# Two-layer GNN kernel: initial credits on the hand-back semaphores, with the wait thresholds restated across all five engines

A Trainium2 kernel in raw Bass, reviewed for correctness before it was run.

## The reference

~~~python
import numpy as np
import jax
import jax.numpy as jnp
def _softmax(x, axis=-1):
    return jax.nn.softmax(x, axis=axis)
def _gelu(x):
    return jax.nn.gelu(x, approximate=True)
def _silu(x):
    return jax.nn.silu(x)
def _sigmoid(x):
    return jax.nn.sigmoid(x)
def _layernorm(x, axis=-1, eps=1e-05):
    m = jnp.mean(x, axis=axis, keepdims=True)
    v = jnp.var(x, axis=axis, keepdims=True)
    return (x - m) / jnp.sqrt(v + eps)
def _scatter_add(tgt, idx, src, axis=0):
    return tgt.at[idx].add(src)
def _segment_sum(src, seg, n):
    return jax.ops.segment_sum(src, seg, n)
kernel_name = 'mk_gnn_preln_d2_gnn_r8_0fe3b5'
def setup_inputs(seed: int=0):
    np.random.seed(seed)
    _w = jnp.asarray
    def _rec_inputs():
        import jax
        import jax.numpy as jnp
        _gk = jax.random.key(seed)
        x = -0.0005121 + 1.001 * jax.random.normal(jax.random.fold_in(_gk, 1), (6250, 64), jnp.float32)
        src = jax.random.randint(jax.random.fold_in(_gk, 2), (200000,), 0, 6250, jnp.int32)
        dst = jnp.minimum((6250 * jax.random.uniform(jax.random.fold_in(_gk, 3), (200000,)) ** 2.0).astype(jnp.int32), 49999)
        _o = jnp.argsort(dst, stable=True)
        src = src[_o]
        dst = dst[_o]
        edge_attr_64 = -2.25437e-05 + 0.999858 * jax.random.normal(jax.random.fold_in(_gk, 12), (200000, 64), jnp.float32)
        edge_weight = jax.random.uniform(jax.random.fold_in(_gk, 13), (200000,), jnp.float32, 0.0, 1)
        return (x, src, dst, edge_attr_64, edge_weight)
    x, src, dst, edge_attr_64, edge_weight = _rec_inputs()
    def _L0_gnn_setup():
        import jax, jax.numpy as jnp
        import numpy as np
        N_NODES = 6250
        N_EDGES = 100000
        D_IN = 64
        D_OUT = 64
        key = jax.random.key(seed)
        k_x, k_src, k_dst, k_w, k_b = jax.random.split(key, 5)
        x = jax.random.normal(k_x, (N_NODES, D_IN), dtype=jnp.float32)
        edge_src = jax.random.randint(k_src, (N_EDGES,), 0, N_NODES, dtype=jnp.int64)
        edge_dst = jax.random.randint(k_dst, (N_EDGES,), 0, N_NODES, dtype=jnp.int64)
        edge_w = jnp.ones((N_EDGES,), dtype=jnp.float32)
        W = jax.random.normal(k_w, (D_IN, D_OUT), dtype=jnp.float32) * (1.0 / np.sqrt(D_IN))
        b = jax.random.normal(k_b, (D_OUT,), dtype=jnp.float32) * 0.01
        return {'x': x, 'edge_src': edge_src, 'edge_dst': edge_dst, 'edge_w': edge_w, 'W': W, 'b': b}
    _L0_gnn_all = _L0_gnn_setup()
    _L0_gnn_in = {k: v for k, v in _L0_gnn_all.items() if k in ('W', 'b')}
    del _L0_gnn_all
    def _L1_gnn_setup():
        import jax, jax.numpy as jnp
        import numpy as np
        N_NODES = 12500
        N_EDGES = 125000
        D_NODE = 64
        D_EDGE = 64
        key = jax.random.key(seed)
        ks = jax.random.split(key, 8)
        node_features = jax.random.normal(ks[0], (N_NODES, D_NODE), dtype=jnp.float32)
        edge_features = jax.random.normal(ks[1], (N_EDGES, D_EDGE), dtype=jnp.float32)
        src = jax.random.randint(ks[2], (N_EDGES,), 0, N_NODES)
        tgt = jax.random.randint(ks[3], (N_EDGES,), 0, N_NODES)
        fan_msg = D_NODE + D_EDGE
        W_msg = jax.random.uniform(ks[4], (fan_msg, D_NODE), dtype=jnp.float32, minval=-1.0 / np.sqrt(fan_msg), maxval=1.0 / np.sqrt(fan_msg))
        b_msg = jnp.zeros((D_NODE,), dtype=jnp.float32)
        W_upd = jax.random.uniform(ks[5], (D_NODE, D_NODE), dtype=jnp.float32, minval=-1.0 / np.sqrt(D_NODE), maxval=1.0 / np.sqrt(D_NODE))
        b_upd = jnp.zeros((D_NODE,), dtype=jnp.float32)
        eps = jnp.zeros((1,), dtype=jnp.float32)
        return {'node_features': node_features, 'edge_features': edge_features, 'W_msg': W_msg, 'b_msg': b_msg, 'W_upd': W_upd, 'b_upd': b_upd, 'eps': eps, 'src': src, 'tgt': tgt}
    _L1_gnn_all = _L1_gnn_setup()
    _L1_gnn_in = {k: v for k, v in _L1_gnn_all.items() if k in ('W_msg', 'b_msg', 'W_upd', 'b_upd', 'eps')}
    del _L1_gnn_all
    return {'x': x, 'src': src, 'dst': dst, 'edge_attr_64': edge_attr_64, 'edge_weight': edge_weight, 'L0_gnn_W': _L0_gnn_in['W'], 'L0_gnn_b': _L0_gnn_in['b'], 'L1_gnn_W_msg': _L1_gnn_in['W_msg'], 'L1_gnn_b_msg': _L1_gnn_in['b_msg'], 'L1_gnn_W_upd': _L1_gnn_in['W_upd'], 'L1_gnn_b_upd': _L1_gnn_in['b_upd'], 'L1_gnn_eps': _L1_gnn_in['eps']}
def reference(x, src, dst, edge_attr_64, edge_weight, L0_gnn_W, L0_gnn_b, L1_gnn_W_msg, L1_gnn_b_msg, L1_gnn_W_upd, L1_gnn_b_upd, L1_gnn_eps):
    import jax
    import jax.numpy as jnp
    def _L0_gnn_ref(x, edge_src, edge_dst, edge_w, W, b):
        import jax, jax.numpy as jnp
        import numpy as np
        N_NODES = 6250
        N_EDGES = 100000
        D_IN = 64
        D_OUT = 64
        h = x @ W + b
        msgs = edge_w[:, None] * h[edge_src]
        agg = jax.ops.segment_sum(msgs, edge_dst, num_segments=N_NODES)
        deg = jax.ops.segment_sum(edge_w, edge_dst, num_segments=N_NODES)
        agg = agg / (deg[:, None] + 1e-06)
        return jax.nn.relu(agg)
    def _L1_gnn_ref(node_features, edge_features, W_msg, b_msg, W_upd, b_upd, eps, src, tgt):
        import jax, jax.numpy as jnp
        import numpy as np
        N_NODES = 12500
        N_EDGES = 125000
        D_NODE = 64
        D_EDGE = 64
        src_feats = node_features[src]
        msg_in = jnp.concatenate([src_feats, edge_features], axis=-1)
        messages = jax.nn.gelu(msg_in @ W_msg + b_msg)
        agg = jax.ops.segment_sum(messages, tgt, num_segments=node_features.shape[0])
        h = (1.0 + eps) * node_features + agg
        out = jax.nn.gelu(h @ W_upd + b_upd)
        return out
    h = jnp.maximum(_layernorm(x, axis=-1), 0.0)
    x = x + _L0_gnn_ref(h, src, dst, edge_weight, L0_gnn_W, L0_gnn_b)
    h = jnp.maximum(_layernorm(x, axis=-1), 0.0)
    x = x + _L1_gnn_ref(h, edge_attr_64, L1_gnn_W_msg, L1_gnn_b_msg, L1_gnn_W_upd, L1_gnn_b_upd, L1_gnn_eps, src, dst)
    return x
_drawn_inputs = setup_inputs
def setup_inputs(seed=0):
    import zlib
    import numpy as np
    out = dict(_drawn_inputs(seed))
    spreads = {'L1_gnn_b_msg': (0.0, 0.1), 'L1_gnn_b_upd': (0.0, 0.382)}
    factors = {'edge_weight': 3.58, 'L0_gnn_b': 8.0}
    for name, (base, spread) in spreads.items():
        noise = np.random.default_rng([zlib.crc32(name.encode()), seed]).standard_normal(out[name].shape)
        drawn = base * np.exp(spread * noise) if base else spread * noise
        out[name] = jnp.asarray(drawn.astype(out[name].dtype))
    for name, factor in factors.items():
        out[name] = (out[name] * factor).astype(out[name].dtype)
    return out
~~~

## The kernel before

This version passed the check below.

~~~python
import concourse.bass as bass
from concourse import mybir
from contextlib import ExitStack
def two_layer_gnn(
    nc: bass.Bass,
    x: bass.AP,
    src: bass.AP,
    dst: bass.AP,
    edge_attr: bass.AP,
    edge_weight: bass.AP,
    W0: bass.AP,
    b0: bass.AP,
    W_msg: bass.AP,
    b_msg: bass.AP,
    W_upd: bass.AP,
    b_upd: bass.AP,
    eps: bass.AP,
    out: bass.AP,
):
    fp32 = mybir.dt.float32
    i32 = mybir.dt.int32
    u32 = mybir.dt.uint32
    ALU = mybir.AluOpType
    ACT = mybir.ActivationFunctionType
    AX = mybir.AxisListType
    N, D = x.shape
    E = src.shape[0]
    P = 128
    PN = 125
    KN = 5
    CHUNK = PN * KN
    NC = N // CHUNK
    assert NC * CHUNK == N
    J = 8
    G = P * J
    SLOTS = 4
    NG = -(-E // G)
    NG = -(-NG // SLOTS) * SLOTS
    BODIES = NG // SLOTS
    LAST = NG - 1
    assert (NG - 1) * G < E <= NG * G
    TWICE = NG * G - E
    assert TWICE % J == 0
    WIN = 128
    MAXW = -(-N // WIN)
    DA = D + 1
    HALF = (P, NG - P)
    LN_EPS = 1e-5
    DEG_EPS = 1e-6
    h0_table = nc.dram_tensor("h0_table", (N, D), fp32, kind="Internal").ap()
    p1_table = nc.dram_tensor("p1_table", (N, D), fp32, kind="Internal").ap()
    x_view = x.rearrange("(c p k) d -> c p (k d)", p=PN, k=KN)
    out_view = out.rearrange("(c p k) d -> c p (k d)", p=PN, k=KN)
    h0_view = h0_table.rearrange("(c p k) d -> c p (k d)", p=PN, k=KN)
    p1_view = p1_table.rearrange("(c p k) d -> c p (k d)", p=PN, k=KN)
    ctx = ExitStack()
    with ctx:
        def sb(name, shape, dt=fp32):
            return ctx.enter_context(nc.sbuf_tensor(name, shape, dt))
        def pb(name, shape, dt=fp32):
            return ctx.enter_context(nc.psum_tensor(name, shape, dt))
        def sem(name):
            return ctx.enter_context(nc.semaphore(name))
        ident = sb("ident", [P, P])
        iota_i = sb("iota_i", [P, WIN], i32)
        iota = sb("iota", [P, WIN])
        ones_row = sb("ones_row", [1, P])
        W0_sb = sb("W0_sb", [DA, D])
        W1a_sb = sb("W1a_sb", [DA, D])
        W1b_sb = sb("W1b_sb", [P, P])
        Wu_sb = sb("Wu_sb", [DA, D])
        eps_sb = sb("eps_sb", [D, 1])
        scale1 = sb("scale1", [D, 1])
        raw = sb("raw", [P, 2, G], i32)
        raw_f = sb("raw_f", [P, 2, G])
        src_tab = sb("src_tab", [P, NG * J], i32)
        dw_tab = sb("dw_tab", [P, NG, 2, J])
        stat = sb("stat", [P, 2, 4])
        stat_i = sb("stat_i", [P, 2, 1], i32)
        row_f = sb("row_f", [1, 3, NG])
        zero_row = sb("zero_row", [1, NG])
        row_i = sb("row_i", [1, NG, 4], i32)
        base_bc = sb("base_bc", [P, NG])
        x_sb = sb("x_sb", [PN, NC, KN * D])
        sums0 = sb("sums0", [DA, N + WIN])
        sums1 = sb("sums1", [DA, N + WIN])
        ln_c = sb("ln_c", [PN, KN * D])
        ln_s = sb("ln_s", [PN, KN * D])
        ln_h = sb("ln_h", [PN, KN * D])
        ln_m = sb("ln_m", [PN, 6, KN])
        hT = sb("hT", [DA, KN * PN])
        t_out = sb("t_out", [PN, KN * D])
        stage = sb("stage", [DA, KN * PN])
        idx = sb("idx", [P, SLOTS, J], i32)
        rows = sb("rows", [P, SLOTS, J, DA])
        ea = sb("ea", [P, SLOTS, J * D])
        eT = sb("eT", [P, J // 2 * P])
        pre = sb("pre", [P, J * D])
        msg = sb("msg", [P, J * D])
        dw = sb("dw", [P, 2, J])
        onehot = sb("onehot", [P, J, WIN])
        tick = sb("tick", [1, 1])
        psA = pb("psA", [P, 512])
        psB = pb("psB", [P, 512])
        psC = pb("psC", [P, 2, 512])
        psW = pb("psW", [DA, WIN])
        psT = pb("psT", [P, J // 2 * P])
        psM = pb("psM", [P, J * D])
        s_w = sem("weights_loaded")
        s_x = sem("x_loaded")
        s_raw = sem("edge_array_loaded")
        s_raw_used = sem("edge_array_converted")
        s_const = sem("constants_ready")
        s_identf = sem("identity_step")
        s_passed = sem("waits_passed")
        s_meta = sem("meta_step")
        s_dvm = sem("edge_table_step")
        s_tr = sem("edge_table_transposed")
        s_trc = sem("edge_table_copied")
        s_stat_t = sem("stats_transposed")
        s_base_ps = sem("base_broadcast")
        s_tables = sem("edge_tables_ready")
        s_ln = [sem("ln0_step"), sem("ln1_step")]
        s_var = [sem("variance0_ready"), sem("variance1_ready")]
        s_std = [sem("std0_ready"), sem("std1_ready")]
        s_h = [sem("h0_ready"), sem("h1_ready")]
        s_ht = [sem("h0_transposed"), sem("h1_transposed")]
        s_htc = [sem("h0_T_copied"), sem("h1_T_copied")]
        s_seed = sem("sums1_seeded")
        s_tab = [sem("table0_multiplied"), sem("table1_multiplied")]
        s_tabc = [sem("table0_copied"), sem("table1_copied")]
        s_tabw = [sem("table0_written"), sem("table1_written")]
        s_agg_t = sem("sums0_transposed")
        s_stage = sem("sums_staged")
        s_idx = [sem(f"idx_ready{s}") for s in range(SLOTS)]
        s_gat = [sem(f"gathered{s}") for s in range(SLOTS)]
        s_used = [sem(f"rows_used{s}") for s in range(SLOTS)]
        s_ea = [sem(f"edge_attr_loaded{s}") for s in range(SLOTS)]
        s_dw = [sem("dw0_ready"), sem("dw1_ready")]
        s_oh = [sem("onehot0_ready"), sem("onehot1_ready")]
        s_win = [sem("window0_summed"), sem("window1_summed")]
        s_acc = [sem("window0_added"), sem("window1_added")]
        s_et = sem("edge_attr_transposed")
        s_etc = sem("edge_attr_T_copied")
        s_em = sem("edge_attr_multiplied")
        s_pre = sem("message_sum_ready")
        s_msg = sem("message_ready")
        s_zero = sem("sums0_zeroed")
        s_fin_mm = sem("update_multiplied")
        s_fin_g = sem("update_gelu")
        s_fin = sem("update_added")
        s_out = sem("out_written")
        block = ctx.enter_context(nc.Block())
        def apart(engine):
            engine.sem_inc(s_passed, 1)
        EDGE_ARRAYS = (dst, src, edge_weight)
        @block.sync
        def _(sp):
            sp.dma_start(W0_sb[0:D, :], W0).then_inc(s_w, 16)
            sp.dma_start(W0_sb[D:DA, :], b0.rearrange("(a n) -> a n", a=1)).then_inc(s_w, 16)
            sp.dma_start(W1a_sb[0:D, :], W_msg[0:D, :]).then_inc(s_w, 16)
            sp.dma_start(W1a_sb[D:DA, :], b_msg.rearrange("(a n) -> a n", a=1)).then_inc(s_w, 16)
            sp.wait_ge(s_const, 1)
            for h in range(2):
                sp.dma_start(W1b_sb[h * D:(h + 1) * D, h * D:(h + 1) * D], W_msg[D:2 * D, :]).then_inc(s_w, 16)
            sp.dma_start(Wu_sb[0:D, :], W_upd).then_inc(s_w, 16)
            sp.dma_start(Wu_sb[D:DA, :], b_upd.rearrange("(a n) -> a n", a=1)).then_inc(s_w, 16)
            sp.dma_start(eps_sb[:, :], eps.rearrange("(a n) -> a n", a=1).to_broadcast([D, 1])).then_inc(s_w, 16)
            sp.dma_start(x_sb[:, :, :], x_view.rearrange("c p f -> p c f")).then_inc(s_x, 16)
            for n, a in enumerate(EDGE_ARRAYS):
                if n == 1:
                    sp.wait_ge(s_raw_used, 1)
                if n == 2:
                    sp.wait_ge(s_tr, 4)
                to = raw if a is not edge_weight else raw_f
                sp.dma_start(to[:, 0, :], a[0:P * G].rearrange("(r e) -> r e", e=G)).then_inc(s_raw, 16)
                sp.dma_start(to[0:HALF[1] - 1, 1, :],
                             a[P * G:LAST * G].rearrange("(r e) -> r e", e=G)).then_inc(s_raw, 16)
                sp.dma_start(to[HALF[1] - 1:HALF[1], 1, :],
                             a[E - G:E].rearrange("(r e) -> r e", e=G)).then_inc(s_raw, 16)
            with sp.Fori(0, NC) as c:
                sp.wait_ge(s_tabc[0], c + 1)
                sp.dma_start(h0_view[bass.ds(c, 1), :, :].rearrange("a p f -> (a p) f"),
                             t_out[:, :]).then_inc(s_tabw[0], 16)
            def load_ea(g, s):
                at = g * G if not (isinstance(g, int) and g == LAST) else E - G
                v = edge_attr[bass.ds(at, G), :].rearrange("(p j) d -> p (j d)", j=J)
                sp.dma_start(ea[:, s, :], v).then_inc(s_ea[s], 16)
            for s in range(SLOTS):
                load_ea(s, s)
            with sp.Fori(0, NC) as c:
                sp.wait_ge(s_tabc[1], c + 1)
                sp.dma_start(p1_view[bass.ds(c, 1), :, :].rearrange("a p f -> (a p) f"),
                             t_out[:, :]).then_inc(s_tabw[1], 16)
            with sp.Fori(0, BODIES - 2) as b:
                for s in range(SLOTS):
                    sp.wait_ge(s_et, b * SLOTS + (s + 1))
                    load_ea((b + 1) * SLOTS + s, s)
            for s in range(SLOTS):
                sp.wait_ge(s_et, (BODIES - 2) * SLOTS + s + 1)
                load_ea((BODIES - 1) * SLOTS + s, s)
            with sp.Fori(0, NC) as c:
                sp.wait_ge(s_fin, c + 1)
                sp.dma_start(out_view[bass.ds(c, 1), :, :].rearrange("a p f -> (a p) f"),
                             t_out[:, :]).then_inc(s_out, 16)
            sp.wait_ge(s_out, NC * 16)
        @block.gpsimd
        def _(pool):
            nc.gpsimd.memset(W1b_sb[:, :], 0.0).then_inc(s_const, 1)
            nc.gpsimd.memset(ident[:, :], 0.0).then_inc(s_identf, 1)
            pool.wait_ge(s_identf, 1)
            nc.gpsimd.affine_select(out=ident[:, :], in_=ident[:, :], compare_op=ALU.not_equal, fill=1.0,
                                    base=0, pattern=[[-1, P]], channel_multiplier=1).then_inc(s_const, 1)
            nc.gpsimd.iota(iota_i[:, :], pattern=[[1, WIN]], base=0, channel_multiplier=0).then_inc(s_const, 1)
            nc.gpsimd.memset(ones_row[:, :], 1.0).then_inc(s_const, 1)
            nc.gpsimd.memset(rows[:, :, :, D:DA], 1.0).then_inc(s_const, 1)
            nc.gpsimd.memset(sums0[:, :], 0.0).then_inc(s_zero, 1)
            pool.wait_ge(s_zero, 1)
            nc.gpsimd.memset(sums1[D:DA, :], 1.0).then_inc(s_zero, 1)
            pool.wait_ge(s_zero, 2)
            nc.gpsimd.memset(sums1[0:D, N:N + WIN], 0.0).then_inc(s_zero, 1)
            nc.gpsimd.memset(hT[D:DA, :], 1.0).then_inc(s_zero, 1)
            for layer, table in ((0, h0_table), (1, p1_table)):
                pool.wait_ge(s_tabw[layer], 16 * NC)
                with pool.Fori(0, BODIES) as b:
                    for s in range(SLOTS):
                        pool.wait_ge(s_idx[s], layer * BODIES + b + 1)
                        pool.wait_ge(s_used[s], layer * BODIES + b)
                        apart(pool)
                        for j in range(J):
                            nc.gpsimd.indirect_dma_start(
                                out=rows[:, s, j, 0:D], out_offset=None, in_=table[:, :],
                                in_offset=bass.IndirectOffsetOnAxis(ap=idx[:, s, j:j + 1].bitcast(u32), axis=0),
                            ).then_inc(s_gat[s], 16)
        @block.scalar
        def _(act):
            def copy_idx(g, s):
                nc.scalar.copy(idx[:, s, :], src_tab[:, bass.ds(g * J, J)]).then_inc(s_idx[s], 1)
            def std(layer, c):
                act.wait_ge(s_var[layer], c + 1)
                nc.scalar.activation(ln_m[:, 3, :], ln_m[:, 2, :], ACT.Sqrt).then_inc(s_std[layer], 1)
            def table_chunk(layer, c):
                act.wait_ge(s_ht[layer], c + 1)
                nc.scalar.copy(hT[0:D, 0:4 * PN], psA[0:D, 0:4 * PN])
                nc.scalar.copy(hT[0:D, 4 * PN:5 * PN], psB[0:D, 0:PN]).then_inc(s_htc[layer], 1)
                if layer == 1:
                    act.wait_ge(s_htc[layer], c + 1)
                    for k in range(KN):
                        seed = nc.scalar.activation(
                            sums1[0:D, bass.ds(c * CHUNK, CHUNK)].rearrange("f (p k) -> f k p", k=KN)[:, k, :],
                            hT[0:D, k * PN:(k + 1) * PN], ACT.Copy, scale=scale1[:, 0:1])
                    seed.then_inc(s_seed, 1)
                act.wait_ge(s_tab[layer], c + 1)
                act.wait_ge(s_tabw[layer], 16 * c)
                nc.scalar.copy(t_out[:, :], psC[0:PN, 0, 0:KN * D]).then_inc(s_tabc[layer], 1)
            act.wait_ge(s_zero, 4)
            with act.Fori(0, NC) as c:
                std(0, c)
                table_chunk(0, c)
            act.wait_ge(s_tables, 1)
            for s in range(SLOTS):
                copy_idx(s, s)
            with act.Fori(0, BODIES - 1) as b:
                for s in range(SLOTS):
                    act.wait_ge(s_gat[s], (b + 1) * (16 * J))
                    copy_idx((b + 1) * SLOTS + s, s)
            for s in range(SLOTS):
                act.wait_ge(s_gat[s], BODIES * 16 * J)
                copy_idx(s, s)
            with act.Fori(0, NC) as c:
                std(1, c)
                table_chunk(1, c)
            def message(b, s):
                act.wait_ge(s_et, b * SLOTS + (s + 1))
                nc.scalar.copy(eT[:, :], psT[:, :]).then_inc(s_etc, 1)
                act.wait_ge(s_pre, b * SLOTS + (s + 1))
                act.wait_ge(s_used[(s - 1) % SLOTS], BODIES + b + (0 if s == 0 else 1))
                nc.scalar.activation(msg[:, :], pre[:, :], ACT.Gelu_apprx_tanh).then_inc(s_msg, 1)
            with act.Fori(0, BODIES - 1) as b:
                for s in range(SLOTS):
                    message(b, s)
                    copy_idx((b + 1) * SLOTS + s, s)
            for s in range(SLOTS):
                message(BODIES - 1, s)
            with act.Fori(0, NC) as c:
                act.wait_ge(s_fin_mm, c + 1)
                nc.scalar.activation(ln_h[:, :], psC[0:PN, 0, 0:KN * D], ACT.Gelu_apprx_tanh).then_inc(s_fin_g, 1)
        @block.tensor
        def _(pe):
            pe.wait_ge(s_const, 5)
            pe.wait_ge(s_w, 16 * 9)
            n = 0
            for a in range(3):
                for half in range(2):
                    r = HALF[half]
                    pe.wait_ge(s_raw_used, a + 1)
                    if n:
                        pe.wait_ge(s_trc, n)
                    for j in range(J):
                        v = raw_f[0:r, half, :].rearrange("r (p j) -> r j p", j=J)
                        last = nc.tensor.transpose(psC[:, j // 4, (j % 4) * P:(j % 4) * P + r],
                                                   v[:, j, :], ident[0:r, 0:r])
                    last.then_inc(s_tr, 1)
                    n += 1
                if a == 0:
                    pe.wait_ge(s_meta, 1)
                    for half in range(2):
                        r = HALF[half]
                        for q in range(2):
                            last = nc.tensor.transpose(psA[0:1, q * 256 + half * P:q * 256 + half * P + r],
                                                       stat[0:r, half, q * 3:q * 3 + 1], ident[0:r, 0:r])
                    last.then_inc(s_stat_t, 1)
                    pe.wait_ge(s_meta, 2)
                    nc.tensor.matmul(psB[:, 0:NG], ones_row[:, :], row_f[:, 0, :],
                                     start=True, stop=True).then_inc(s_base_ps, 1)
            def table(layer, c, W):
                pe.wait_ge(s_h[layer], c + 1)
                apart(pe)
                for k in range(KN):
                    to = psA[0:D, k * PN:(k + 1) * PN] if k < 4 else psB[0:D, 0:PN]
                    last = nc.tensor.transpose(to, ln_h[:, k * D:(k + 1) * D], ident[0:PN, 0:PN])
                last.then_inc(s_ht[layer], 1)
                pe.wait_ge(s_htc[layer], c + 1)
                pe.wait_ge(s_tabc[layer], c)
                for k in range(KN):
                    last = nc.tensor.matmul(psC[0:PN, 0, k * D:(k + 1) * D], hT[:, k * PN:(k + 1) * PN],
                                            W[:, :], start=True, stop=True)
                last.then_inc(s_tab[layer], 1)
            pe.wait_ge(s_trc, n)
            pe.wait_ge(s_meta, 3)
            pe.wait_ge(s_zero, 4)
            with pe.Fori(0, NC) as c:
                table(0, c, W0_sb)
            def windows(layer, g, lhs, width):
                count = pe.value_load(row_i[0:1, bass.ds(g, 1), 1], min_val=1, max_val=MAXW)
                first = pe.value_load(row_i[0:1, bass.ds(g, 1), 2], min_val=0, max_val=MAXW * NG)
                with pe.Fori(0, count) as i:
                    pe.wait_ge(s_oh[layer], first + i + 1)
                    pe.wait_ge(s_acc[layer], first + i)
                    for j in range(J):
                        last = nc.tensor.matmul(psW[0:width, :], lhs(j), onehot[:, j, :],
                                                start=(j == 0), stop=(j == J - 1))
                    last.then_inc(s_win[layer], 1)
            pe.wait_ge(s_tables, 1)
            with pe.Fori(0, BODIES) as b:
                for s in range(SLOTS):
                    pe.wait_ge(s_gat[s], (b + 1) * (16 * J))
                    windows(0, b * SLOTS + s, lambda j, s=s: rows[:, s, j, :], DA)
            with pe.Fori(0, NC) as c:
                pe.wait_ge(s_stage, c + 1)
                apart(pe)
                for k in range(KN):
                    v = stage[:, :].rearrange("f (p k) -> f k p", k=KN)
                    last = nc.tensor.transpose(psM[0:PN, k * DA:(k + 1) * DA], v[:, k, :], ident[0:DA, 0:DA])
                last.then_inc(s_agg_t, 1)
                table(1, c, W1a_sb)
            with pe.Fori(0, BODIES) as b:
                for s in range(SLOTS):
                    g1 = b * SLOTS + (s + 1)
                    pe.wait_ge(s_ea[s], (b + 1) * 16)
                    for q in range(J // 2):
                        last = nc.tensor.transpose(psT[:, q * P:(q + 1) * P], ea[:, s, q * P:(q + 1) * P],
                                                   ident[:, :])
                    last.then_inc(s_et, 1)
                    pe.wait_ge(s_etc, g1)
                    for q in range(J // 2):
                        last = nc.tensor.matmul(psM[:, q * P:(q + 1) * P], eT[:, q * P:(q + 1) * P],
                                                W1b_sb[:, :], start=True, stop=True)
                    last.then_inc(s_em, 1)
                    pe.wait_ge(s_msg, g1)
                    windows(1, b * SLOTS + s, lambda j: msg[:, j * D:(j + 1) * D], D)
            with pe.Fori(0, NC) as c:
                pe.wait_ge(s_stage, NC + c + 1)
                pe.wait_ge(s_fin_g, c)
                for k in range(KN):
                    v = stage[:, :].rearrange("f (p k) -> f k p", k=KN)
                    last = nc.tensor.matmul(psC[0:PN, 0, k * D:(k + 1) * D], v[:, k, :], Wu_sb[:, :],
                                            start=True, stop=True)
                last.then_inc(s_fin_mm, 1)
        @block.vector
        def _(dve):
            v3 = lambda t: t.rearrange("p (k d) -> p k d", d=D)
            chain = [0]
            def meta(ins):
                chain[0] += 1
                ins.then_inc(s_dvm, 1)
                dve.wait_ge(s_dvm, chain[0])
            dve.wait_ge(s_const, 5)
            meta(nc.vector.tensor_copy(iota[:, :], iota_i[:, :]))
            meta(nc.vector.memset(zero_row[:, :], 0.0))
            dve.wait_ge(s_w, 16 * 9)
            meta(nc.vector.tensor_scalar_add(scale1[:, :], eps_sb[:, :], 1.0))
            def convert(n):
                dve.wait_ge(s_raw, 48 * (n + 1))
                if n:
                    dve.wait_ge(s_tr, 2 * n)
                nc.vector.tensor_copy(raw_f[:, 0, :], raw[:, 0, :])
                nc.vector.tensor_copy(raw_f[0:HALF[1], 1, :], raw[0:HALF[1], 1, :]).then_inc(s_raw_used, 1)
                dve.wait_ge(s_raw_used, n + 1)
            def take(n, to):
                for half in range(2):
                    r = HALF[half]
                    dve.wait_ge(s_tr, 2 * n + half + 1)
                    for m in range(2):
                        last = nc.vector.tensor_copy(
                            to[:, half * P:half * P + r, 4 * m:4 * m + 4].rearrange("p g j -> p j g"),
                            psC[:, m, :].rearrange("p (j g) -> p j g", g=P)[:, :, 0:r])
                    last.then_inc(s_trc, 1)
            convert(0)
            for half in range(2):
                r = HALF[half]
                nc.vector.tensor_reduce(stat[0:r, half, 0:1], raw_f[0:r, half, :], AX.X, ALU.min)
                meta(nc.vector.tensor_reduce(stat[0:r, half, 1:2], raw_f[0:r, half, :], AX.X, ALU.max))
                meta(nc.vector.tensor_tensor(stat[0:r, half, 2:3], stat[0:r, half, 1:2], stat[0:r, half, 0:1],
                                             ALU.subtract))
                meta(nc.vector.tensor_copy(stat_i[0:r, half, :], stat[0:r, half, 2:3]))
                meta(nc.vector.tensor_scalar(stat_i[0:r, half, :], stat_i[0:r, half, :], 7, None,
                                             ALU.logical_shift_right))
                meta(nc.vector.tensor_scalar_add(stat[0:r, half, 3:4], stat_i[0:r, half, :], 1.0))
            nc.vector.memset(tick[:, :], 0.0).then_inc(s_meta, 1)
            take(0, dw_tab[:, :, 0, :])
            dve.wait_ge(s_stat_t, 1)
            meta(nc.vector.tensor_copy(row_f[:, 0:2, :],
                                       psA[0:1, :].rearrange("a (q g) -> a q g", q=2)[:, :, 0:NG]))
            meta(nc.vector.tensor_tensor_scan(row_f[:, 2, :], row_f[:, 1, :], zero_row[:, :], 0.0,
                                              ALU.add, ALU.add))
            meta(nc.vector.tensor_tensor(row_f[:, 2, :], row_f[:, 2, :], row_f[:, 1, :], ALU.subtract))
            nc.vector.tensor_copy(row_i[:, :, 0:3].rearrange("a g q -> a q g"), row_f[:, :, :]).then_inc(s_meta, 1)
            dve.wait_ge(s_base_ps, 1)
            nc.vector.tensor_copy(base_bc[:, :], psB[:, 0:NG]).then_inc(s_meta, 1)
            dve.wait_ge(s_meta, 3)
            dve.wait_ge(s_trc, 2)
            meta(nc.vector.tensor_tensor(dw_tab[:, :, 0, :], dw_tab[:, :, 0, :],
                                         base_bc[:, :].unsqueeze(2).to_broadcast([P, NG, J]), ALU.subtract))
            meta(nc.vector.memset(dw_tab[0:TWICE // J, LAST, 0, :], -1e6))
            convert(1)
            take(1, src_tab[:, :].rearrange("p (g j) -> p g j", j=J))
            dve.wait_ge(s_raw, 48 * 3)
            nc.vector.memset(tick[:, :], 0.0).then_inc(s_raw_used, 1)
            take(2, dw_tab[:, :, 1, :])
            dve.wait_ge(s_trc, 6)
            nc.vector.memset(tick[:, :], 0.0).then_inc(s_tables, 1)
            def layer_norm(layer, c, xin, first, steps):
                at = [first]
                def step(ins):
                    at[0] += 1
                    ins.then_inc(s_ln[layer], 1)
                    dve.wait_ge(s_ln[layer], c * steps + at[0])
                    apart(dve)
                m = lambda q: ln_m[:, q, :]
                mb = lambda q: ln_m[:, q, :].unsqueeze(2).to_broadcast([PN, KN, D])
                step(nc.vector.tensor_reduce(m(0), v3(xin), AX.X, ALU.add))
                step(nc.vector.tensor_scalar(m(1), m(0), 1.0 / D, None, ALU.mult))
                step(nc.vector.tensor_tensor(v3(ln_c[:, :]), v3(xin), mb(1), ALU.subtract))
                step(nc.vector.tensor_tensor(ln_s[:, :], ln_c[:, :], ln_c[:, :], ALU.mult))
                step(nc.vector.tensor_reduce(m(4), v3(ln_s[:, :]), AX.X, ALU.add))
                nc.vector.tensor_scalar(m(2), m(4), 1.0 / D, LN_EPS, ALU.mult, ALU.add).then_inc(s_var[layer], 1)
                dve.wait_ge(s_std[layer], c + 1)
                step(nc.vector.reciprocal(m(5), m(3)))
                dve.wait_ge(s_ht[layer], c)
                step(nc.vector.tensor_tensor(v3(ln_c[:, :]), v3(ln_c[:, :]), mb(5), ALU.mult))
                nc.vector.tensor_scalar_max(ln_h[:, :], ln_c[:, :], 0.0).then_inc(s_h[layer], 1)
                assert at[0] == steps
            dve.wait_ge(s_x, 16)
            with dve.Fori(0, NC) as c:
                layer_norm(0, c, x_sb[:, bass.ds(c, 1), :].rearrange("p a f -> p (a f)"), 0, 7)
            def windows(layer, g, width, before=None):
                base = dve.value_load(row_i[0:1, bass.ds(g, 1), 0], min_val=0, max_val=N - 1)
                count = dve.value_load(row_i[0:1, bass.ds(g, 1), 1], min_val=1, max_val=MAXW)
                first = dve.value_load(row_i[0:1, bass.ds(g, 1), 2], min_val=0, max_val=MAXW * NG)
                dve.wait_ge(s_dw[layer], g + first)
                nc.vector.tensor_copy(dw[:, :, :], dw_tab[:, bass.ds(g, 1), :, :].rearrange("p a q j -> p (a q) j")).then_inc(s_dw[layer], 1)
                with dve.Fori(0, count) as i:
                    k = first + i
                    dve.wait_ge(s_dw[layer], g + k + 1)
                    for j in range(J):
                        if layer == 0:
                            last = nc.vector.tensor_scalar(onehot[:, j, :], iota[:, :], dw[:, 0, j:j + 1],
                                                           dw[:, 1, j:j + 1], ALU.is_equal, ALU.mult)
                        else:
                            last = nc.vector.tensor_scalar(onehot[:, j, :], iota[:, :], dw[:, 0, j:j + 1],
                                                           None, ALU.is_equal)
                    last.then_inc(s_oh[layer], 1)
                    dve.wait_ge(s_oh[layer], k + 1)
                    nc.vector.tensor_scalar_add(dw[:, 0, :], dw[:, 0, :], -float(WIN)).then_inc(s_dw[layer], 1)
                    dve.wait_ge(s_win[layer], k + 1)
                    dve.wait_ge(s_acc[layer], k)
                    apart(dve)
                    at = nc.s_assert_within(base + i * WIN, 0, N - 1, skip_runtime_bounds_check_because=(
                        "a group has just enough windows to reach its greatest target, which is below N"))
                    to = (sums0, sums1)[layer][0:width, bass.ds(at, WIN)]
                    nc.vector.tensor_tensor(to, to, psW[0:width, :], ALU.add).then_inc(s_acc[layer], 1)
            dve.wait_ge(s_zero, 4)
            with dve.Fori(0, BODIES) as b:
                for s in range(SLOTS):
                    windows(0, b * SLOTS + s, DA)
                    nc.vector.memset(tick[:, :], 0.0).then_inc(s_used[s], 1)
            total = dve.value_load(row_i[0:1, LAST:LAST + 1, 2], min_val=0, max_val=MAXW * NG)
            tail = dve.value_load(row_i[0:1, LAST:LAST + 1, 1], min_val=1, max_val=MAXW)
            dve.wait_ge(s_acc[0], total + tail)
            apart(dve)
            STEPS = 5 + 7
            with dve.Fori(0, NC) as c:
                dve.wait_ge(s_agg_t, c)
                nc.vector.tensor_copy(stage[:, :], sums0[:, bass.ds(c * CHUNK, CHUNK)]).then_inc(s_stage, 1)
                dve.wait_ge(s_agg_t, c + 1)
                at = [0]
                def step(ins):
                    at[0] += 1
                    ins.then_inc(s_ln[1], 1)
                    dve.wait_ge(s_ln[1], c * STEPS + at[0])
                    apart(dve)
                agg = psM[0:PN, 0:KN * DA].rearrange("p (k f) -> p k f", f=DA)
                xc = x_sb[:, bass.ds(c, 1), :].rearrange("p a f -> p (a f)")
                step(nc.vector.tensor_scalar_add(ln_m[:, 0, :], agg[:, :, D], DEG_EPS))
                step(nc.vector.reciprocal(ln_m[:, 1, :], ln_m[:, 0, :]))
                step(nc.vector.tensor_tensor(v3(ln_c[:, :]), agg[:, :, 0:D],
                                             ln_m[:, 1, :].unsqueeze(2).to_broadcast([PN, KN, D]), ALU.mult))
                step(nc.vector.tensor_scalar_max(ln_s[:, :], ln_c[:, :], 0.0))
                step(nc.vector.tensor_tensor(xc, xc, ln_s[:, :], ALU.add))
                layer_norm(1, c, xc, 5, STEPS)
            dve.wait_ge(s_seed, NC)
            with dve.Fori(0, BODIES) as b:
                for s in range(SLOTS):
                    g1 = b * SLOTS + (s + 1)
                    dve.wait_ge(s_em, g1)
                    dve.wait_ge(s_gat[s], BODIES * 16 * J + (b + 1) * (16 * J))
                    dve.wait_ge(s_msg, g1 - 1)
                    nc.vector.tensor_tensor(v3(pre[:, :]), v3(psM[:, :]), rows[:, s, :, 0:D],
                                            ALU.add).then_inc(s_pre, 1)
                    windows(1, b * SLOTS + s, D)
                    nc.vector.memset(tick[:, :], 0.0).then_inc(s_used[s], 1)
            total1 = dve.value_load(row_i[0:1, LAST:LAST + 1, 2], min_val=0, max_val=MAXW * NG)
            tail1 = dve.value_load(row_i[0:1, LAST:LAST + 1, 1], min_val=1, max_val=MAXW)
            dve.wait_ge(s_acc[1], total1 + tail1)
            apart(dve)
            with dve.Fori(0, NC) as c:
                dve.wait_ge(s_fin_mm, c)
                nc.vector.tensor_copy(stage[:, :], sums1[:, bass.ds(c * CHUNK, CHUNK)]).then_inc(s_stage, 1)
                dve.wait_ge(s_fin_g, c + 1)
                dve.wait_ge(s_out, c * 16)
                nc.vector.tensor_tensor(t_out[:, :], ln_h[:, :],
                                        x_sb[:, bass.ds(c, 1), :].rearrange("p a f -> p (a f)"),
                                        ALU.add).then_inc(s_fin, 1)
_INS = ["x", "src", "dst", "edge_attr_64", "edge_weight", "L0_gnn_W", "L0_gnn_b", "L1_gnn_W_msg",
        "L1_gnn_b_msg", "L1_gnn_W_upd", "L1_gnn_b_upd", "L1_gnn_eps"]
_OUTS = [((6250, 64), "float32")]
def kernel(**inputs):
    import numpy as _np
    import concourse.bacc as _bacc
    from concourse import mybir as _mybir
    from concourse.bass_utils import run_bass_kernel_spmd as _run
    nc = _bacc.Bacc("TRN2", target_bir_lowering=False, num_devices=1)
    arrays, args = {}, []
    for name in _INS:
        a = _np.ascontiguousarray(inputs[name])
        arrays[f"in_{name}_dram"] = a
        args.append(nc.dram_tensor(f"in_{name}_dram", a.shape, _mybir.dt.from_np(a.dtype), kind="ExternalInput").ap())
    for i, (shape, dtype) in enumerate(_OUTS):
        dt = _mybir.dt.from_np(_np.dtype(dtype))
        args.append(nc.dram_tensor(f"out_{i}_dram", shape, dt, kind="ExternalOutput").ap())
    two_layer_gnn(nc, *args)
    r = _run(nc, [arrays], core_ids=[0])
    got = tuple(r.results[0][f"out_{i}_dram"] for i in range(len(_OUTS)))
    return got[0]
~~~

## The change

Many loops of this kernel wait for a buffer to be handed back, and on their first trip that wait asks for a count of zero. The change makes the sync engine credit each such semaphore once at the start: 1 for those raised by compute engines, and 16 for the three raised by DMA completions. Every wait on those semaphores is raised by the same amount. Each first-trip wait then rests on a real increment, and the order of the work and the arithmetic stay as they were.

~~~diff
--- before.py
+++ after.py
@@ -155,8 +155,12 @@
             engine.sem_inc(s_passed, 1)
         EDGE_ARRAYS = (dst, src, edge_weight)
         @block.sync
         def _(sp):
+            for one in [*s_used, *s_acc, *s_tabc, *s_ht, *s_dw, s_agg_t, s_fin_mm, s_fin_g, s_msg]:
+                sp.sem_inc(one, 1)
+            for one in (*s_tabw, s_out):
+                sp.sem_inc(one, 16)
             sp.dma_start(W0_sb[0:D, :], W0).then_inc(s_w, 16)
             sp.dma_start(W0_sb[D:DA, :], b0.rearrange("(a n) -> a n", a=1)).then_inc(s_w, 16)
             sp.dma_start(W1a_sb[0:D, :], W_msg[0:D, :]).then_inc(s_w, 16)
             sp.dma_start(W1a_sb[D:DA, :], b_msg.rearrange("(a n) -> a n", a=1)).then_inc(s_w, 16)
@@ -178,9 +182,9 @@
                              a[P * G:LAST * G].rearrange("(r e) -> r e", e=G)).then_inc(s_raw, 16)
                 sp.dma_start(to[HALF[1] - 1:HALF[1], 1, :],
                              a[E - G:E].rearrange("(r e) -> r e", e=G)).then_inc(s_raw, 16)
             with sp.Fori(0, NC) as c:
-                sp.wait_ge(s_tabc[0], c + 1)
+                sp.wait_ge(s_tabc[0], c + 2)
                 sp.dma_start(h0_view[bass.ds(c, 1), :, :].rearrange("a p f -> (a p) f"),
                              t_out[:, :]).then_inc(s_tabw[0], 16)
             def load_ea(g, s):
                 at = g * G if not (isinstance(g, int) and g == LAST) else E - G
@@ -188,9 +192,9 @@
                 sp.dma_start(ea[:, s, :], v).then_inc(s_ea[s], 16)
             for s in range(SLOTS):
                 load_ea(s, s)
             with sp.Fori(0, NC) as c:
-                sp.wait_ge(s_tabc[1], c + 1)
+                sp.wait_ge(s_tabc[1], c + 2)
                 sp.dma_start(p1_view[bass.ds(c, 1), :, :].rearrange("a p f -> (a p) f"),
                              t_out[:, :]).then_inc(s_tabw[1], 16)
             with sp.Fori(0, BODIES - 2) as b:
                 for s in range(SLOTS):
@@ -202,9 +206,9 @@
             with sp.Fori(0, NC) as c:
                 sp.wait_ge(s_fin, c + 1)
                 sp.dma_start(out_view[bass.ds(c, 1), :, :].rearrange("a p f -> (a p) f"),
                              t_out[:, :]).then_inc(s_out, 16)
-            sp.wait_ge(s_out, NC * 16)
+            sp.wait_ge(s_out, 16 + NC * 16)
         @block.gpsimd
         def _(pool):
             nc.gpsimd.memset(W1b_sb[:, :], 0.0).then_inc(s_const, 1)
             nc.gpsimd.memset(ident[:, :], 0.0).then_inc(s_identf, 1)
@@ -220,13 +224,13 @@
             pool.wait_ge(s_zero, 2)
             nc.gpsimd.memset(sums1[0:D, N:N + WIN], 0.0).then_inc(s_zero, 1)
             nc.gpsimd.memset(hT[D:DA, :], 1.0).then_inc(s_zero, 1)
             for layer, table in ((0, h0_table), (1, p1_table)):
-                pool.wait_ge(s_tabw[layer], 16 * NC)
+                pool.wait_ge(s_tabw[layer], 16 + 16 * NC)
                 with pool.Fori(0, BODIES) as b:
                     for s in range(SLOTS):
                         pool.wait_ge(s_idx[s], layer * BODIES + b + 1)
-                        pool.wait_ge(s_used[s], layer * BODIES + b)
+                        pool.wait_ge(s_used[s], layer * BODIES + b + 1)
                         apart(pool)
                         for j in range(J):
                             nc.gpsimd.indirect_dma_start(
                                 out=rows[:, s, j, 0:D], out_offset=None, in_=table[:, :],
@@ -239,9 +243,9 @@
             def std(layer, c):
                 act.wait_ge(s_var[layer], c + 1)
                 nc.scalar.activation(ln_m[:, 3, :], ln_m[:, 2, :], ACT.Sqrt).then_inc(s_std[layer], 1)
             def table_chunk(layer, c):
-                act.wait_ge(s_ht[layer], c + 1)
+                act.wait_ge(s_ht[layer], c + 2)
                 nc.scalar.copy(hT[0:D, 0:4 * PN], psA[0:D, 0:4 * PN])
                 nc.scalar.copy(hT[0:D, 4 * PN:5 * PN], psB[0:D, 0:PN]).then_inc(s_htc[layer], 1)
                 if layer == 1:
                     act.wait_ge(s_htc[layer], c + 1)
@@ -250,9 +254,9 @@
                             sums1[0:D, bass.ds(c * CHUNK, CHUNK)].rearrange("f (p k) -> f k p", k=KN)[:, k, :],
                             hT[0:D, k * PN:(k + 1) * PN], ACT.Copy, scale=scale1[:, 0:1])
                     seed.then_inc(s_seed, 1)
                 act.wait_ge(s_tab[layer], c + 1)
-                act.wait_ge(s_tabw[layer], 16 * c)
+                act.wait_ge(s_tabw[layer], 16 * c + 16)
                 nc.scalar.copy(t_out[:, :], psC[0:PN, 0, 0:KN * D]).then_inc(s_tabc[layer], 1)
             act.wait_ge(s_zero, 4)
             with act.Fori(0, NC) as c:
                 std(0, c)
@@ -273,18 +277,18 @@
             def message(b, s):
                 act.wait_ge(s_et, b * SLOTS + (s + 1))
                 nc.scalar.copy(eT[:, :], psT[:, :]).then_inc(s_etc, 1)
                 act.wait_ge(s_pre, b * SLOTS + (s + 1))
-                act.wait_ge(s_used[(s - 1) % SLOTS], BODIES + b + (0 if s == 0 else 1))
+                act.wait_ge(s_used[(s - 1) % SLOTS], BODIES + b + (1 if s == 0 else 2))
                 nc.scalar.activation(msg[:, :], pre[:, :], ACT.Gelu_apprx_tanh).then_inc(s_msg, 1)
             with act.Fori(0, BODIES - 1) as b:
                 for s in range(SLOTS):
                     message(b, s)
                     copy_idx((b + 1) * SLOTS + s, s)
             for s in range(SLOTS):
                 message(BODIES - 1, s)
             with act.Fori(0, NC) as c:
-                act.wait_ge(s_fin_mm, c + 1)
+                act.wait_ge(s_fin_mm, c + 2)
                 nc.scalar.activation(ln_h[:, :], psC[0:PN, 0, 0:KN * D], ACT.Gelu_apprx_tanh).then_inc(s_fin_g, 1)
         @block.tensor
         def _(pe):
             pe.wait_ge(s_const, 5)
@@ -320,9 +324,9 @@
                     to = psA[0:D, k * PN:(k + 1) * PN] if k < 4 else psB[0:D, 0:PN]
                     last = nc.tensor.transpose(to, ln_h[:, k * D:(k + 1) * D], ident[0:PN, 0:PN])
                 last.then_inc(s_ht[layer], 1)
                 pe.wait_ge(s_htc[layer], c + 1)
-                pe.wait_ge(s_tabc[layer], c)
+                pe.wait_ge(s_tabc[layer], c + 1)
                 for k in range(KN):
                     last = nc.tensor.matmul(psC[0:PN, 0, k * D:(k + 1) * D], hT[:, k * PN:(k + 1) * PN],
                                             W[:, :], start=True, stop=True)
                 last.then_inc(s_tab[layer], 1)
@@ -335,9 +339,9 @@
                 count = pe.value_load(row_i[0:1, bass.ds(g, 1), 1], min_val=1, max_val=MAXW)
                 first = pe.value_load(row_i[0:1, bass.ds(g, 1), 2], min_val=0, max_val=MAXW * NG)
                 with pe.Fori(0, count) as i:
                     pe.wait_ge(s_oh[layer], first + i + 1)
-                    pe.wait_ge(s_acc[layer], first + i)
+                    pe.wait_ge(s_acc[layer], first + i + 1)
                     for j in range(J):
                         last = nc.tensor.matmul(psW[0:width, :], lhs(j), onehot[:, j, :],
                                                 start=(j == 0), stop=(j == J - 1))
                     last.then_inc(s_win[layer], 1)
@@ -366,13 +370,13 @@
                     for q in range(J // 2):
                         last = nc.tensor.matmul(psM[:, q * P:(q + 1) * P], eT[:, q * P:(q + 1) * P],
                                                 W1b_sb[:, :], start=True, stop=True)
                     last.then_inc(s_em, 1)
-                    pe.wait_ge(s_msg, g1)
+                    pe.wait_ge(s_msg, g1 + 1)
                     windows(1, b * SLOTS + s, lambda j: msg[:, j * D:(j + 1) * D], D)
             with pe.Fori(0, NC) as c:
                 pe.wait_ge(s_stage, NC + c + 1)
-                pe.wait_ge(s_fin_g, c)
+                pe.wait_ge(s_fin_g, c + 1)
                 for k in range(KN):
                     v = stage[:, :].rearrange("f (p k) -> f k p", k=KN)
                     last = nc.tensor.matmul(psC[0:PN, 0, k * D:(k + 1) * D], v[:, k, :], Wu_sb[:, :],
                                             start=True, stop=True)
@@ -456,9 +460,9 @@
                 step(nc.vector.tensor_reduce(m(4), v3(ln_s[:, :]), AX.X, ALU.add))
                 nc.vector.tensor_scalar(m(2), m(4), 1.0 / D, LN_EPS, ALU.mult, ALU.add).then_inc(s_var[layer], 1)
                 dve.wait_ge(s_std[layer], c + 1)
                 step(nc.vector.reciprocal(m(5), m(3)))
-                dve.wait_ge(s_ht[layer], c)
+                dve.wait_ge(s_ht[layer], c + 1)
                 step(nc.vector.tensor_tensor(v3(ln_c[:, :]), v3(ln_c[:, :]), mb(5), ALU.mult))
                 nc.vector.tensor_scalar_max(ln_h[:, :], ln_c[:, :], 0.0).then_inc(s_h[layer], 1)
                 assert at[0] == steps
             dve.wait_ge(s_x, 16)
@@ -467,13 +471,13 @@
             def windows(layer, g, width, before=None):
                 base = dve.value_load(row_i[0:1, bass.ds(g, 1), 0], min_val=0, max_val=N - 1)
                 count = dve.value_load(row_i[0:1, bass.ds(g, 1), 1], min_val=1, max_val=MAXW)
                 first = dve.value_load(row_i[0:1, bass.ds(g, 1), 2], min_val=0, max_val=MAXW * NG)
-                dve.wait_ge(s_dw[layer], g + first)
+                dve.wait_ge(s_dw[layer], g + first + 1)
                 nc.vector.tensor_copy(dw[:, :, :], dw_tab[:, bass.ds(g, 1), :, :].rearrange("p a q j -> p (a q) j")).then_inc(s_dw[layer], 1)
                 with dve.Fori(0, count) as i:
                     k = first + i
-                    dve.wait_ge(s_dw[layer], g + k + 1)
+                    dve.wait_ge(s_dw[layer], g + k + 2)
                     for j in range(J):
                         if layer == 0:
                             last = nc.vector.tensor_scalar(onehot[:, j, :], iota[:, :], dw[:, 0, j:j + 1],
                                                            dw[:, 1, j:j + 1], ALU.is_equal, ALU.mult)
@@ -483,9 +487,9 @@
                     last.then_inc(s_oh[layer], 1)
                     dve.wait_ge(s_oh[layer], k + 1)
                     nc.vector.tensor_scalar_add(dw[:, 0, :], dw[:, 0, :], -float(WIN)).then_inc(s_dw[layer], 1)
                     dve.wait_ge(s_win[layer], k + 1)
-                    dve.wait_ge(s_acc[layer], k)
+                    dve.wait_ge(s_acc[layer], k + 1)
                     apart(dve)
                     at = nc.s_assert_within(base + i * WIN, 0, N - 1, skip_runtime_bounds_check_because=(
                         "a group has just enough windows to reach its greatest target, which is below N"))
                     to = (sums0, sums1)[layer][0:width, bass.ds(at, WIN)]
@@ -496,15 +500,15 @@
                     windows(0, b * SLOTS + s, DA)
                     nc.vector.memset(tick[:, :], 0.0).then_inc(s_used[s], 1)
             total = dve.value_load(row_i[0:1, LAST:LAST + 1, 2], min_val=0, max_val=MAXW * NG)
             tail = dve.value_load(row_i[0:1, LAST:LAST + 1, 1], min_val=1, max_val=MAXW)
-            dve.wait_ge(s_acc[0], total + tail)
+            dve.wait_ge(s_acc[0], total + tail + 1)
             apart(dve)
             STEPS = 5 + 7
             with dve.Fori(0, NC) as c:
-                dve.wait_ge(s_agg_t, c)
+                dve.wait_ge(s_agg_t, c + 1)
                 nc.vector.tensor_copy(stage[:, :], sums0[:, bass.ds(c * CHUNK, CHUNK)]).then_inc(s_stage, 1)
-                dve.wait_ge(s_agg_t, c + 1)
+                dve.wait_ge(s_agg_t, c + 2)
                 at = [0]
                 def step(ins):
                     at[0] += 1
                     ins.then_inc(s_ln[1], 1)
@@ -524,22 +528,22 @@
                 for s in range(SLOTS):
                     g1 = b * SLOTS + (s + 1)
                     dve.wait_ge(s_em, g1)
                     dve.wait_ge(s_gat[s], BODIES * 16 * J + (b + 1) * (16 * J))
-                    dve.wait_ge(s_msg, g1 - 1)
+                    dve.wait_ge(s_msg, g1)
                     nc.vector.tensor_tensor(v3(pre[:, :]), v3(psM[:, :]), rows[:, s, :, 0:D],
                                             ALU.add).then_inc(s_pre, 1)
                     windows(1, b * SLOTS + s, D)
                     nc.vector.memset(tick[:, :], 0.0).then_inc(s_used[s], 1)
             total1 = dve.value_load(row_i[0:1, LAST:LAST + 1, 2], min_val=0, max_val=MAXW * NG)
             tail1 = dve.value_load(row_i[0:1, LAST:LAST + 1, 1], min_val=1, max_val=MAXW)
-            dve.wait_ge(s_acc[1], total1 + tail1)
+            dve.wait_ge(s_acc[1], total1 + tail1 + 1)
             apart(dve)
             with dve.Fori(0, NC) as c:
-                dve.wait_ge(s_fin_mm, c)
+                dve.wait_ge(s_fin_mm, c + 1)
                 nc.vector.tensor_copy(stage[:, :], sums1[:, bass.ds(c * CHUNK, CHUNK)]).then_inc(s_stage, 1)
-                dve.wait_ge(s_fin_g, c + 1)
-                dve.wait_ge(s_out, c * 16)
+                dve.wait_ge(s_fin_g, c + 2)
+                dve.wait_ge(s_out, c * 16 + 16)
                 nc.vector.tensor_tensor(t_out[:, :], ln_h[:, :],
                                         x_sb[:, bass.ds(c, 1), :].rearrange("p a f -> p (a f)"),
                                         ALU.add).then_inc(s_fin, 1)
 _INS = ["x", "src", "dst", "edge_attr_64", "edge_weight", "L0_gnn_W", "L0_gnn_b", "L1_gnn_W_msg",
~~~

## The check

The check is the build for the chip, then a run in the instruction-level simulator with its race detector on. The run must end, and the outputs must be finite and agree with the reference within bounds. The ways it can end:

A. it passes
B. a data race: two accesses to the same memory (SBUF, PSUM or DRAM) that nothing orders, a PSUM bank conflict among them
C. a semaphore race: a wait that different increments can meet, or an increment or clear that is not ordered with a wait and can change what the wait sees
D. deadlock or hang: instructions wait on each other for ever, whether the build finds the cycle, the simulator stops, or the run times out
E. NaN or inf turns up in an output or on the way
F. wrong values: finite, but they differ from the reference by more than the check allows
G. a read of memory that was never written or still holds another tile's data, or an access out of bounds
H. the build refuses the kernel: no space, an operand or instruction that the hardware rules do not allow, or a check of the builder such as low-precision accumulation
I. the chip stops the program with an error

## The review, before the run

The data path is untouched, so the risk lies in three places: a wait that was missed, a credit that stands in for a real increment, and the mixing of sequencer and DMA increments.

**Coverage.** Every use of the credited semaphores, checked against the whole file:
- `s_used`: the pool gather wait (`+ b + 1`) and the wait in `message` (`1 if s == 0 else 2`). Both are raised.
- `s_acc`: PE `first + i + 1`, DVE `k + 1`, and the two totals `+ 1`.
- `s_tabc`: two SP loops at `c + 2`, PE at `c + 1`.
- `s_ht`: ACT `c + 2`, DVE `c + 1`.
- `s_dw`: `g + first + 1` and `g + k + 2`.
- `s_agg_t`: `c + 1` and `c + 2`.
- `s_fin_mm`: ACT `c + 2`, DVE `c + 1`. `s_fin_g`: PE `c + 1`, DVE `c + 2`.
- `s_msg`: PE `g1 + 1`, DVE `g1`.
- `s_tabw`: pool `16 + 16 * NC`, ACT `16 * c + 16`.
- `s_out`: DVE `c * 16 + 16`, final SP wait `16 + NC * 16`.

No old threshold remains. The similarly named `s_htc`, `s_tab`, `s_fin` and `s_stage` are neither credited nor raised, which is consistent.

**Deadlock.** The credits are SP's first instructions and wait for nothing. Every threshold rises by exactly the credit, so every wait that could be met before can be met now. With NC = 10, `s_out` ends at 16 + 160 = 176, which is what SP waits for. With BODIES = 49, each `s_used` ends at 1 + 98, and the highest wait on it asks for 98 or 99.

**Can a real increment take the credit's place?** It cannot if the first non-SP increment of each semaphore comes after a wait that only the credit can meet.
- `s_ht`: DVE waits for 1 before it raises `s_h`, and PE's first `s_ht` increment needs `s_h`.
- `s_tabc`: PE waits for 1 before the matmuls that raise `s_tab`, and ACT needs `s_tab` first.
- `s_used`: pool waits for 1 before the gather. DVE's increment follows `s_win`, which follows `s_gat`.
- `s_dw`, `s_acc`: DVE itself waits before its own first increment.
- `s_agg_t`, `s_fin_mm`: DVE waits before raising `s_stage`, which PE needs.
- `s_fin_g`: PE waits before the matmuls that let ACT run.
- `s_msg`: DVE waits for 1 before `s_pre`, which ACT needs.

The credit is therefore always ordered before the other increments. A wait for v + 1 still means v real completions, so reuse of `psW`, `psC`, `hT`, `ln_h`, `stage`, `msg` and `rows` is protected as before.

**DMA semaphores.** These deserve the least trust: `sp.sem_inc(one, 16)` on `s_tabw` and `s_out`. The Trainium skill, "DMA: Bandwidth & Descriptors", advises a dedicated semaphore that is zero at its first DMA use, and here it holds 16. A builder or simulator that enforces this would refuse the kernel.

The counting itself is sound. SP adds the 16 ahead of its own DMAs in program order. Only one table write is in flight at a time, because ACT waits for `16 * c + 16` before it refills `t_out`. DVE does the same through `s_out`. Partial DMA increments thus cannot add up across two transfers, and all thresholds stay multiples of 16.

**First-trip values in dynamic windows.** For g = 0 and first = 0, the copy of `dw` waits for 1, which is the credit. The one-hot build waits for 2, which is the credit plus the copy. After that window's subtraction the count is 3. If group 0 has one window, group 1 has first = 1 and waits for 1 + 1 + 1 = 3, which matches.

**Rest.** No tile, PSUM bank, shape, dtype, index or operand changes. The added `+ 1` terms use the same register arithmetic as existing waits. `sem_inc` is already used on other engines through `apart`. Nothing new is read unwritten, and the numerics equal those of the passing version.

Chances: A 83%, B 2%, C 6%, D 3%, E 0.5%, F 1%, G 0.5%, H 3%, I 1%.

Forecast: A

## The result

The version passed the check.

## Which parts matter

Each of these was run through the same check:

- the change without its part at lines 206 to 243 (from `sp.wait_ge(s_out, NC * 16)`) of the kernel before: read memory that it had not written, or went out of bounds ("RuntimeError: Attempt to read data for psum tensor psA (id: 1) accessed memory that's partially uninitialized")
- the change without its part at lines 254 to 324 (from `act.wait_ge(s_tabw[layer], 16 * c)`) of the kernel before: failed with a data race ("RaceCondition: Single-core race (core 0) / WRITE(t_out) without proper synchronization with prior op READ(t_out) that updates table0_written to 32, but this WRITE only waited on table0_written >= 16. The prior op is SDMA packets on HWDGE queue of SP (qSPDynamicHW) engines 0,1,2,3,4 (#19 on engine 0). / Prior Instruction I-105 :  SP DMACopy out=[dt.float32@h0_table_set:R[SP_tmp_103][[320, 125], [1, 320]], R64[SP_bcreg1_lo:SP_bcreg1_hi]] in=[dt.float32@t_out_set:[[320, 125], [1, 320]], R64[SP_bcreg1_lo:SP_bcreg1_hi]] queue=qSPDynamicHW mode=Copy oob_is_err")
- the change without its part at lines 500 to 541 (from `dve.wait_ge(s_acc[0], total + tail)`) of the kernel before: read memory that it had not written, or went out of bounds ("RuntimeError: Attempt to read data for psum tensor psM (id: 6) accessed memory that's uninitialized")

## Why

**The rule that holds everywhere.** SP's first instructions add 1 (or 16) to each listed semaphore, and each wait on those semaphores asks for that much more. A wait that used to mean v completions still means v completions. Three runs with a block of the raised waits put back each failed, and each named failure follows from one credited wait left too low.

**`s_ht`, transposes into `psA`.** ACT now waits with `act.wait_ge(s_ht[layer], c + 2)`. On trip 0 that is 2: the credit plus PE's transposes. With lines 206 to 243 put back, the wait asks for 1 and the credit alone meets it. ACT can then copy `psA[0:D, 0:4 * PN]` before PE has filled it. The run stopped on `psA` as "partially uninitialized". Partial fits the code: the earlier stat transposes wrote only pieces of row 0 of `psA`.

**`s_tabw`, reuse of `t_out`.** The line is `act.wait_ge(s_tabw[layer], 16 * c + 16)`. After trip 0's store the count is 16 + 16 = 32, and trip 1 asks for 32. With lines 254 to 324 put back, trip 1 asks for 16, which is the credit alone. ACT can then overwrite `t_out` while the store is still reading it. The tool said the same: the read "updates table0_written to 32, but this WRITE only waited on table0_written >= 16". It was a data race, because DMA packets still reading the buffer were not ordered with the write.

**`s_agg_t`, transposes into `psM`.** DVE reads the aggregate after `dve.wait_ge(s_agg_t, c + 2)`. With lines 500 to 541 put back, trip 0 asks for 1 and the credit meets it, so DVE reads `psM` before PE's first write there. Nothing earlier in the kernel writes `psM`, and the run reported it as uninitialised.

**Order of the credit itself.** A count alone does not say which increments made it up. In this kernel, for each credited semaphore, some engine passes a wait that only the credit can meet before the first real increment becomes possible. DVE's `dve.wait_ge(s_ht[layer], c + 1)` stands before the instruction that raises `s_h`, and PE needs `s_h` to transpose. PE's `pe.wait_ge(s_tabc[layer], c + 1)` stands before the matmuls that ACT needs. `dve.wait_ge(s_msg, g1)` stands before `s_pre`. For `s_tabw` and `s_out`, SP issues both the credit and the DMAs, credit first. The passing run agrees: no semaphore race was reported.

**Moving counts.** In `windows`, `s_dw` before group g holds 1 credit, g copies and `first` subtractions, which is `g + first + 1`. Inside the loop the copy adds one more and each earlier trip another, which is `g + k + 2`. The totals `total + tail + 1` and `total1 + tail1 + 1` count every window add plus the credit.

**The end of the run.** NC is 10, so `s_out` reaches 16 + 160 = 176, and SP waits for `16 + NC * 16`. The old 160 would be met by the credit and nine full stores, so it would not cover the tenth. That wait was among those put back in the first partial run, which failed earlier at `psA`. Its own effect is therefore not run.

**What the evidence does not settle.** Each partial run put back several waits and shows only the first failure. No wait was put back alone, and no failure was shown for the waits on `s_used`, `s_acc`, `s_tabc`, `s_dw`, `s_msg`, `s_fin_mm`, `s_fin_g` and `s_out`. Leaving out the credits while keeping the raised waits was not run. By the counts it would hang, because waits such as DVE's first one on `s_ht` would ask for 1 with nothing to supply it.

## On a chip

The Trainium skill, "DMA: Bandwidth & Descriptors", says a DMA semaphore must be 0 at its first DMA use. Here `s_tabw` and `s_out` hold 16 by then, and the build and simulator accepted that. Nothing shown tells whether a chip does.

## The review in hindsight

The forecast of A was right. Two steps decided it. The first was the list of every wait on every credited semaphore, with none left at its old threshold. The partial runs, each with several waits put back, show failures that trace to such an omission at `s_ht`, `s_tabw` and `s_agg_t`.

The second was the question "Can a real increment take the credit's place?", answered for each semaphore raised by compute engines with the wait that only the credit can meet. That closed the semaphore-race case, which matching counts alone would have left open.

The review gave least trust to `sp.sem_inc(one, 16)` on the DMA semaphores and put 3% on a refusal. The check raised no objection, so that doubt now belongs to a run on a chip. Its claim that only one table write is in flight at a time rests on `16 * c + 16`, and the second partial run showed that very line to be necessary. No real flaw stands out.

## What to carry to other kernels

When a semaphore gets a starting credit, list every wait on it, on every engine, and raise each by the credit. One wait left low can be met a whole increment early, and in the runs here that showed up as an uninitialised read or as a buffer overwritten in flight. For each semaphore, also find what orders the credit before the first real increment, such as a wait that only the credit can meet or, for DMAs, the credit coming first on the engine that issues them. Count the thresholds over the first two trips. A semaphore raised by DMAs is best left without a credit, because the Trainium skill says that it must be 0 at its first DMA use; the credit of 16 here was accepted by the build and the simulator and is not shown to be safe on a chip.
